# A change to a kernel

A Trainium2 kernel in raw Bass. Each change is traced through the code before it is run; then its result is given, and at the end why.

## The inputs

From the reference program:

~~~python
kernel_name = 'mk_adj_resnorm_d2_adj_64_ac3c1c'
~~~

The reference program's inputs, by name, type and shape:

~~~text
x: float32 [4096, 64]
adj: float32 [4096, 4096]
L0_gnn_W1: float32 [64, 64]
L0_gnn_wih1: float32 [192, 64]
L0_gnn_whh1: float32 [192, 64]
L0_gnn_bih1: float32 [192]
L0_gnn_bhh1: float32 [192]
L0_gnn_W2: float32 [64, 64]
L0_gnn_wih2: float32 [192, 64]
L0_gnn_whh2: float32 [192, 64]
L0_gnn_bih2: float32 [192]
L0_gnn_bhh2: float32 [192]
L1_gnn_weight: float32 [64, 64]
L1_gnn_bias: float32 [64]
~~~

## The kernel

This version passes the check below. Parts that the changes do not touch are left out, as marked.

~~~python
from contextlib import ExitStack
import concourse.bass as bass
from concourse import mybir
F32 = mybir.dt.float32
BF16 = mybir.dt.bfloat16
F16 = mybir.dt.float16
U8 = mybir.dt.uint8
U16 = mybir.dt.uint16
I32 = mybir.dt.int32
ALU = mybir.AluOpType
ACT = mybir.ActivationFunctionType
AX_X = mybir.AxisListType.X
P = 128
N = 4096
D = 64
CW = 512
NCH = N // CW
KT = CW // P
NT = N // P
NP = NT // 2
NQ = NT // 4
PW = 2 * CW
QW = 4 * CW
SLOTS = 8
NEIGH = 100
BIG = 128
CODE_SHIFT = 27
EXP_ONE = 1 << 23
EPS = 1e-5
RSUMS = NT - 2
SET_POOL = 13
ACC_READY = 4
P1_GATES, P1_SIG, P1_T, P1_TANH, P1_H, P1_RELU, P1_NODE, P1_OUT = 0, 1, 2, 3, 4, 5, 5, 6
P2_GATES, P2_SIG, P2_T, P2_TANH, P2_H, P2_RELU, P2_NODE = 1, 2, 3, 4, 5, 6, 7
P2_SQUARE, P2_NORM, P2_X1T, P2_SUP, P2_SPLIT, P2_CENTER = 8, 9, 11, 12, 14, 15
BLOCKS = {0: 0, 2: 1, 4: 2, 6: 3, 8: 4, 10: 5, 12: 6, 13: 7}
LAST_ACT = [(6, 0), (6, 2), (6, 4), (6, 6), (7, 0), (7, 2), (7, 1), (7, 3), (7, 4), (7, 6)]
LAST_DVE = [(6, 7), (6, 1), (6, 3), (6, 5), (7, 5), (7, 7)]
LAST_ACT_STEPS, LAST_DVE_STEPS = [1, 3, 5, 7, 9, 12], [1, 6, 10, 12]
def build(nc, adj_t, x_t, w1, w2, wih1_t, whh1_t, wih2_t, whh2_t, bih1, bhh1, bih2, bhh2,
          weight_t, bias, out, h_dram):
    with ExitStack() as ctx:
        def sb(name, shape, dt):
            return ctx.enter_context(nc.sbuf_tensor(name, shape, dt))
        def sem(name):
            return ctx.enter_context(nc.semaphore(name))
        codes = sb("codes", [P, NCH * NT * CW], U8)
        x_t_sb = codes[0:D, (NCH - 1) * NT * CW:].bitcast(F32)
        stream = sb("stream", [P, SLOTS, PW], F32)
        s_in = sb("s_in", [P, NT * D], F32)
        x1b = s_in
        s_mid = sb("s_mid", [P, NT * D], F32)
        end = s_mid[:, :].rearrange("p (r k d) -> p r k d", k=KT, d=D)
        y, ysq, o_n = end[:, 0:4], end[:, 4:6], end[:, 6:8]
        shared = sb("shared", [P, NCH * CW], F32)
        out_acc = shared[:, :]
# ... lines 57 to 72 left out
        var = sb("var", [P, 4, KT], F32)
        rstd = sb("rstd", [P, 4, KT], F32)
        mhalf = sb("mhalf", [P, KT], F32)
        sup = sb("sup", [P, KT, 2, D], F16)
        w_rz = [sb(f"w_rz{i}", [P, P], F32) for i in range(2)]
        w_n = [sb(f"w_n{i}", [P, P], F32) for i in range(2)]
        w12 = sb("w12", [P, D], F32)
        b_i = sb("b_i", [P, 2], F32)
        b_h = sb("b_h", [P, 2], F32)
        b_rz = sb("b_rz", [P, 2], F32)
        b_n = sb("b_n", [P, 2], F32)
        w_t = sb("w_t", [P, D], F32)
        ones_f = sb("ones_f", [D, P], F32)
        w_max = sb("w_max", [P, 4], F32)
# ... lines 87 to 95 left out
        code_bias = sb("code_bias", [P, 1], F32)
        m_acc, rz_ps, n_ps, spare_ps = [
            ctx.enter_context(nc.psum_tensor(f"bank{i}", [P, CW], F32)) for i in range(4)]
        node_ps = rz_ps
        cnt = [ctx.enter_context(nc.psum_tensor(f"wide{i}", [P, PW], F32)) for i in range(2)]
        out_ps = [cnt[0][:, 0:CW], cnt[1][:, 0:CW], cnt[0][:, CW:PW], cnt[1][:, CW:PW]]
        end_ps = out_ps + [spare_ps, m_acc, n_ps, rz_ps]
        def acc_part(b, part):
            return out_acc[:, b * CW:(b + 1) * CW].rearrange("p (t h d) -> p t h d", h=2, d=D)[
                :, :, part, :]
        def last_w(c, b):
            at = b * NT * CW + (c - (NCH - 2)) * 2 * KT * CW
            return codes[:, at:at + 2 * KT * CW].bitcast(BF16)
        def nodes(ps):
            return ps[:, 0:KT * D].rearrange("p (k d) -> p k d", d=D)
        x_first, x_rest, consts_loaded = sem("x_first"), sem("x_rest"), sem("consts_loaded")
        adj_in = [sem(f"adj_in{i}") for i in range(SLOTS)]
        pair_used, mask_made, rsum_made = sem("pair_used"), sem("mask_made"), sem("rsum_made")
        cnt_done, codes_made = sem("cnt_done"), sem("codes_made")
        xw_done, xw_copied = sem("xw_done"), sem("xw_copied")
        high_copied, low_copied, m_ready = sem("high_copied"), sem("low_copied"), sem("m_ready")
        state_in, rz_done, gates_done = sem("state_in"), sem("rz_done"), sem("gates_done")
        rz_made = sem("rz_made")
        t_made, n_made, d_made, h_made = sem("t_made"), sem("n_made"), sem("d_made"), sem("h_made")
        h_stored, node_done, s_mid_made = sem("h_stored"), sem("node_done"), sem("s_mid_made")
        x_c_in, sq_made, sums_of_sq = sem("x_c_in"), sem("sq_made"), sem("sums_of_sq")
        var_made, rstd_made, x1_made = sem("var_made"), sem("rstd_made"), sem("x1_made")
        xb_made, centred, x1b_made = sem("xb_made"), sem("centred"), sem("x1b_made")
        x1t_done, x1t_copied = sem("x1t_done"), sem("x1t_copied")
        sup_done, sup_high, sup_made = sem("sup_done"), sem("sup_high"), sem("sup_made")
        wexp_made = [sem(f"wexp_made{i}") for i in range(2)]
        last_by_act, last_by_dve = sem("last_by_act"), sem("last_by_dve")
        block_done, acc_added = sem("block_done"), sem("acc_added")
        parts_summed, base_made = sem("parts_summed"), sem("base_made")
        half_made, y_made, o_made = sem("half_made"), sem("y_made"), sem("o_made")
        out_stored = [sem(f"out_stored{i}") for i in range(2)]
        set_pool, set_dve, scale_made = sem("set_pool"), sem("set_dve"), sem("scale_made")
        w_max_made, bound_done = sem("w_max_made"), sem("bound_done")
        w_s_done, w_s_made = sem("w_s_done"), sem("w_s_made")
        block = ctx.enter_context(nc.Block())
        @block.sync
        def _(sp):
            def slot_free(freed, with_mask):
                sp.wait_ge(pair_used, freed)
                if with_mask:
                    sp.wait_ge(mask_made, freed)
            def load(q, src):
                sp.dma_start(stream[:, q % SLOTS, :], src).then_inc(adj_in[q % SLOTS], 16)
            def state(g, src):
                if g is not None:
                    sp.wait_ge(d_made, g)
                sp.dma_start(mx[D:P, :], src).then_inc(state_in, 16)
            def pass1(ic, first):
                for q in range(NP):
                    if not first or q >= SLOTS:
                        slot_free(ic * NP + q - SLOTS + 1, True)
                    if q == NP - 1:
                        state(None if first else 3 * ic - 2, x_t[:, bass.ts(ic, CW)])
                    load(q, adj_t[ic, NP - 1 - q])
                    if first and q == 1:
                        sp.dma_start(x_t_sb[:, 0:N - CW], x_t[:, 0:N - CW]).then_inc(x_rest, 16)
            def pass2(ic, first):
                for q in range(NP):
                    slot_free((NCH + ic) * NP + q - SLOTS + 1, first and q < SLOTS)
                    if q == NP - 1:
                        sp.wait_ge(h_stored, 16 * (ic + 1))
                        state(3 * (NCH + ic) - 2, h_dram[:, bass.ts(ic, CW)])
                        if not first:
                            sp.wait_ge(node_done, NCH + ic)
                        sp.dma_start(h_c[0:D, :], x_t[:, bass.ts(ic, CW)]).then_inc(x_c_in, 16)
                    load(q, adj_t[ic, q])
            sp.dma_start(x_t_sb[:, N - CW:N], x_t[:, N - CW:N]).then_inc(x_first, 16)
            sp.dma_start(w12[0:D, :], w1).then_inc(x_first, 16)
            pass1(0, True)
            with sp.Fori(1, NCH) as ic:
                pass1(ic, False)
            pass2(0, True)
            with sp.Fori(1, NCH) as ic:
                pass2(ic, False)
            for b in range(NCH):
                sp.wait_ge(o_made, b + 1)
                sp.dma_start(out[b], o_n[:, b % 2]).then_inc(out_stored[b % 2], 16)
            for i in range(2):
                sp.wait_ge(out_stored[i], 16 * (NCH // 2))
            sp.wait_ge(h_stored, 16 * NCH)
        @block.tensor
        def _(pe):
            def x_w1(u):
                if u == 0:
                    pe.wait_ge(x_first, 32)
                if u == 1:
                    pe.wait_ge(x_rest, 16)
                if u >= 2:
                    pe.wait_ge(xw_copied, u - 1)
                c = NCH - 1 - u
                for k in range(KT):
                    last = nc.tensor.matmul((rz_ps, n_ps)[u % 2][:, k * D:(k + 1) * D],
                                            x_t_sb[:, (c * KT + k) * P:(c * KT + k + 1) * P],
                                            w12[0:D, :], start=True, stop=True)
                last.then_inc(xw_done, 1)
            def product(ic, q, pair, s, npass):
                pe.wait_ge(adj_in[q % SLOTS],
                           16 * ((ic + npass * NCH) * (NP // SLOTS) + q // SLOTS + 1))
                for u in range(2):
                    t = 2 * pair + u
                    last = nc.tensor.matmul(m_acc[D * u:D * (u + 1), :], s[:, t * D:(t + 1) * D],
                                            stream[:, q % SLOTS, u * CW:(u + 1) * CW],
                                            start=(q == 0), stop=(q == NP - 1))
                last.then_inc(pair_used, 1)
            def counts(ic, qd, early):
                r = qd % 2
                pe.wait_ge(mask_made, ic * NP + 2 * qd + 2)
                m = [masks[:, r * QW + u * CW:r * QW + (u + 1) * CW] for u in range(4)]
                s = [rsums[:, r * QW + u * CW:r * QW + (u + 1) * CW] for u in range(4)]
# ... lines 210 to 212 left out
                for u in (3, 2, 1, 0):
                    if not early and u % 2:
                        pe.wait_ge(codes_made, 2 * (ic * NQ + qd) - (1 if u == 3 else 0))
                    to = cnt[u // 2][:, (u % 2) * CW:(u % 2 + 1) * CW]
                    last = nc.tensor.matmul(to, tri[:, :], m[u], start=True, stop=s[u] is None)
                    if s[u] is not None:
                        last = nc.tensor.matmul(to, neg_ones[:, :], s[u], start=False, stop=True)
                last.then_inc(cnt_done, 1)
            def gates(g, layer, free):
                pe.wait_ge(m_ready, g + 1)
                pe.wait_ge(state_in, 16 * (g + 1))
                for f in free:
                    pe.wait_ge(*f)
                nc.tensor.matmul(rz_ps[:, :], w_rz[layer][:, :], mx[:, :], start=True, stop=True)\
                    .then_inc(rz_done, 1)
                nc.tensor.matmul(n_ps[:, :], w_n[layer][:, :], mx[:, :], start=True, stop=True)\
                    .then_inc(gates_done, 1)
            def node(g, layer):
                pe.wait_ge(h_made, g + 1)
                if layer:
                    pe.wait_ge(x_c_in, 16 * (g - NCH + 1))
                lo, rhs = (D, w12) if layer == 0 else (0, centre)
                for k in range(KT):
                    last = nc.tensor.matmul(node_ps[:, k * D:(k + 1) * D],
                                            h_c[lo:P, k * P:(k + 1) * P], rhs[lo:P, :],
                                            start=True, stop=True)
                last.then_inc(node_done, 1)
            def x1_turn(c):
                pe.wait_ge(x1_made, c + 1)
                for k in range(KT):
                    last = nc.tensor.matmul(node_ps[0:D, k * P:(k + 1) * P], x1[:, k, :],
                                            ident[:, :], start=True, stop=True)
                last.then_inc(x1t_done, 1)
            def support(c):
                pe.wait_ge(x1t_copied, c + 1)
                for k in range(KT):
                    last = nc.tensor.matmul(node_ps[:, k * D:(k + 1) * D],
                                            x1_t[:, k * P:(k + 1) * P], w_s[:, :],
                                            start=True, stop=True)
                last.then_inc(sup_done, 1)
            def share(to, w, start, stop):
                for t in range(KT):
                    for k in range(KT):
                        last = nc.tensor.matmul(to[:, t * P:(t + 1) * P],
                                                w[:, k * CW + t * P:k * CW + (t + 1) * P],
                                                sup[:, k, :, :], start=start and t + k == 0,
                                                stop=stop and t + k == 2 * KT - 2)
                return last
            def product_block(c, b):
                if b == 0:
                    pe.wait_ge(sup_made, c + 1)
                pe.wait_ge(wexp_made[b % 2], c * (NCH // 2) + b // 2 + 1)
                pe.wait_ge(acc_added, c * NCH + b - 3 + ACC_READY)
                share(out_ps[b % 4], wexp[:, b % 2, :], True, True).then_inc(block_done, 1)
            def last_block(c, b, to, start, stop):
                if (c, b) in LAST_ACT:
                    pe.wait_ge(last_by_act, LAST_ACT.index((c, b)) + 1)
                else:
                    pe.wait_ge(last_by_dve, LAST_DVE.index((c, b)) + 1)
                return share(to, last_w(c, b), start, stop)
            def m_acc_free(g):
                pe.wait_ge(high_copied, g)
                pe.wait_ge(low_copied, g)
            def pass1(ic, first, second=False):
                for qd in range(NQ):
                    if qd == 0 and not first:
                        m_acc_free(ic)
                    if first:
                        pe.wait_ge(xw_copied, qd + 1)
                    for q in (2 * qd, 2 * qd + 1):
                        product(ic, q, NP - 1 - q, s_in, 0)
                    if first and qd < NQ - 1:
                        x_w1(qd + 1)
                    if first and qd == 5:
                        pe.wait_ge(w_max_made, 1)
                        nc.tensor.matmul(spare_ps[:, 0:1], ones_f[:, :], w_max[0:D, 0:1],
                                         start=True, stop=True).then_inc(bound_done, 1)
                    if qd > 0:
                        counts(ic, qd - 1, first and qd == 1)
                    elif not first:
                        counts(ic - 1, NQ - 1, False)
                    if not first:
                        if qd == P1_GATES:
                            gates(ic - 1, 0, [] if second else
                                  [(h_made, ic - 1), (s_mid_made, ic - 1)])
                        if qd == P1_NODE:
                            node(ic - 1, 0)
            x_w1(0)
            pe.wait_ge(set_pool, SET_POOL)
            pass1(0, True)
            pe.wait_ge(scale_made, 1)
            nc.tensor.matmul(spare_ps[0:D, 0:D], w_t[0:D, :], centre_s[0:D, :], start=True,
                             stop=True).then_inc(w_s_done, 1)
            pass1(1, False, True)
            with pe.Fori(2, NCH) as ic:
                pass1(ic, False)
            def pass2(ic, deferred):
                g = NCH + ic - 1
                for q in range(NP):
                    if deferred >= 2 and q in BLOCKS:
                        product_block(ic - 2, BLOCKS[q])
                    if q == 0:
                        m_acc_free(NCH + ic)
                        if deferred == 0:
                            pe.wait_ge(s_mid_made, NCH - 1)
                    if deferred == 0 and q == NP - KT // 2:
                        pe.wait_ge(s_mid_made, NCH)
                    product(ic, q, q, s_mid, 1)
                    if deferred == 0 and q == 0:
                        counts(NCH - 1, NQ - 1, False)
                    if q == P2_GATES:
                        gates(g, 1 if deferred else 0,
                              [(h_made, g), (sup_made, ic - 1) if deferred >= 2 else
                               (s_mid_made, NCH - 1 + deferred)])
                    if q == P2_NODE:
                        node(g, 1 if deferred else 0)
                    if deferred:
                        if q == P2_X1T:
                            x1_turn(ic - 1)
                        if q == P2_SUP:
                            support(ic - 1)
            pass2(0, 0)
            pass2(1, 1)
            pe.wait_ge(codes_made, 2 * NCH * NQ)
            with pe.Fori(2, NCH - 1) as ic:
                pass2(ic, 2)
            pass2(NCH - 1, 3)
            c, g = NCH - 2, 2 * NCH - 1
            pe.wait_ge(sup_made, c + 1)
            last_block(c, 7, spare_ps, True, True).then_inc(block_done, 1)
            gates(g, 1, [(h_made, g)])
            for b in range(4):
                pe.wait_ge(acc_added, c * NCH + b - 3 + ACC_READY)
                last_block(c, b, end_ps[b], True, False)
            m_acc_free(g + 1)
            last_block(c, 5, end_ps[5], True, False)
            pe.wait_ge(acc_added, c * NCH + 1 + ACC_READY)
            last_block(c, 4, end_ps[4], True, False)
            pe.wait_ge(t_made, 2 * (g + 1))
            last_block(c, 6, end_ps[6], True, False)
            node(g, 1)
            x1_turn(NCH - 1)
            support(NCH - 1)
            pe.wait_ge(sup_made, NCH)
            for b in range(NCH):
                last_block(NCH - 1, b, end_ps[b], b == NCH - 1, True).then_inc(block_done, 1)
        @block.scalar
        def _(act):
            act.dma_start(w12[D:P, :], w2).then_inc(consts_loaded, 16)
            for half in range(2):
                act.dma_start(w_t[half * D:(half + 1) * D, :], weight_t).then_inc(consts_loaded, 16)
            act.wait_ge(set_pool, SET_POOL)
            for i, (wih, whh, bi, bh) in enumerate(((wih1_t, whh1_t, bih1, bhh1),
                                                    (wih2_t, whh2_t, bih2, bhh2))):
                act.dma_start(w_rz[i][0:D, :], wih[:, 0:P]).then_inc(consts_loaded, 16)
                act.dma_start(w_rz[i][D:P, :], whh[:, 0:P]).then_inc(consts_loaded, 16)
                act.dma_start(w_n[i][0:D, D:P], wih[:, P:3 * D]).then_inc(consts_loaded, 16)
                act.dma_start(w_n[i][D:P, 0:D], whh[:, P:3 * D]).then_inc(consts_loaded, 16)
                act.dma_start(b_i[:, i:i + 1], bi[0:P, :]).then_inc(consts_loaded, 16)
                act.dma_start(b_h[:, i:i + 1], bh[0:P, :]).then_inc(consts_loaded, 16)
                act.dma_start(b_n[0:D, i:i + 1], bh[P:3 * D, :]).then_inc(consts_loaded, 16)
                act.dma_start(b_n[D:P, i:i + 1], bi[P:3 * D, :]).then_inc(consts_loaded, 16)
            act.dma_start(bias_b[:, :, :], bias).then_inc(consts_loaded, 16)
            def code(ic, qd):
                act.wait_ge(cnt_done, ic * NQ + qd + 1)
                for w in (1, 0):
                    at = (NQ - 1 - qd) * QW + w * PW
                    nc.scalar.activation(codes[:, bass.ds(ic * (NT * CW) + at, PW)], cnt[w][:, :],
                                         ACT.Relu, bias=code_bias[:, :]).then_inc(codes_made, 1)
            def high(g, first):
                act.wait_ge(pair_used, (g + 1) * NP)
                if not first:
                    act.wait_ge(m_ready, g)
                nc.scalar.activation(m_high, m_acc[D:P, :], ACT.Copy).then_inc(high_copied, 1)
            def sigmoids(g, layer, first):
                act.wait_ge(rz_done, g + 1)
                if not first:
                    act.wait_ge(d_made, 3 * g)
                nc.scalar.activation(rz[:, :], rz_ps[:, :], ACT.Sigmoid,
                                     bias=b_rz[:, layer:layer + 1]).then_inc(rz_made, 1)
            def tanh(g, layer):
                act.wait_ge(t_made, 2 * (g + 1))
                nc.scalar.activation(n_g, t_n, ACT.Tanh,
                                     bias=b_n[D:P, layer:layer + 1]).then_inc(n_made, 1)
            def relu(g, first, stored=None, store_to=None):
                act.wait_ge(d_made, 3 * (g + 1))
                if not first:
                    act.wait_ge(node_done, g)
                if stored is not None:
                    act.wait_ge(h_stored, stored)
                nc.scalar.activation(h_c[D:P, :], t_n, ACT.Relu).then_inc(h_made, 1)
                if store_to is not None:
                    act.wait_ge(h_made, g + 1)
                    act.dma_start(store_to, h_c[D:P, :]).then_inc(h_stored, 16)
            def square(c, first):
                act.wait_ge(node_done, NCH + c + 1)
                if not first:
                    act.wait_ge(sums_of_sq, c)
                nc.scalar.activation(sq[:, :, :], nodes(node_ps), ACT.Square).then_inc(sq_made, 1)
            def x1_turned(c):
                act.wait_ge(x1t_done, c + 1)
                nc.scalar.activation(x1_t, node_ps[0:D, :], ACT.Copy).then_inc(x1t_copied, 1)
            def split_high(c, first):
                act.wait_ge(sup_done, c + 1)
                if not first and c < NCH - 1:
                    act.wait_ge(block_done, c * NCH)
                nc.scalar.activation(sup[:, :, 0, :], nodes(node_ps), ACT.Copy)\
                    .then_inc(sup_high, 1)
            def expand(c, b, early=False):
                if not early:
                    act.wait_ge(block_done, c * NCH + b - 1)
                nc.scalar.activation(wexp[:, b % 2, :].bitcast(U16),
                                     codes[:, bass.ds(c * (KT * CW) + b * NT * CW, KT * CW)],
                                     ACT.Copy, scale=float(P)).then_inc(wexp_made[0], 1)
            def expand_last(n):
                c, b = LAST_ACT[n]
                at = c * KT * CW + b * NT * CW
                nc.scalar.activation(last_w(c, b).bitcast(U16), codes[:, at:at + KT * CW],
                                     ACT.Copy, scale=float(P)).then_inc(last_by_act, 1)
            def pass1(ic, first, second=False):
                for qd in range(NQ):
                    if not first and qd == 0:
                        high(ic - 1, second)
                        code(ic - 1, NQ - 2)
                    elif not first and qd == 1:
                        code(ic - 1, NQ - 1)
                    elif qd > 1:
                        code(ic, qd - 2)
                    if not first:
                        if qd == P1_SIG:
                            sigmoids(ic - 1, 0, second)
                        if qd == P1_TANH:
                            tanh(ic - 1, 0)
                        if qd == P1_RELU:
                            relu(ic - 1, second, None if second else 16 * (ic - 1),
                                 h_dram[:, bass.ts(ic - 1, CW)])
            pass1(0, True)
            act.wait_ge(set_dve, 3)
            pass1(1, False, True)
            with act.Fori(2, NCH) as ic:
                pass1(ic, False)
            def pass2(ic, deferred):
                g = NCH + ic - 1
                layer = 1 if deferred else 0
                for q in range(NP):
                    if q == 0:
                        high(g, False)
                        if deferred == 0:
                            code(NCH - 1, NQ - 2)
                            code(NCH - 1, NQ - 1)
                    if q == P2_SIG:
                        sigmoids(g, layer, False)
                    if q == P2_TANH:
                        tanh(g, layer)
                    if q == P2_RELU:
                        if deferred == 0:
                            relu(g, False, 16 * (NCH - 1), h_dram[:, bass.ts(NCH - 1, CW)])
                        else:
                            relu(g, False, 16 * NCH if deferred == 1 else None)
                    if deferred:
                        if q == P2_SQUARE:
                            square(ic - 1, deferred == 1)
                        if q == P2_X1T:
                            x1_turned(ic - 1)
                        if q == P2_SPLIT:
                            split_high(ic - 1, deferred == 1)
                    if deferred >= 2 and q in BLOCKS and BLOCKS[q] % 2 and BLOCKS[q] < NCH - 1:
                        expand(ic - 2, BLOCKS[q] + 1)
                    if deferred == 3 and q in LAST_ACT_STEPS:
                        expand_last(LAST_ACT_STEPS.index(q))
                if deferred in (1, 2):
                    expand(ic - 1, 0, deferred == 1)
            pass2(0, 0)
            pass2(1, 1)
            with act.Fori(2, NCH - 1) as ic:
                pass2(ic, 2)
            pass2(NCH - 1, 3)
            g = 2 * NCH - 1
            high(g, False)
            sigmoids(g, 1, False)
            expand_last(6)
            tanh(g, 1)
            expand_last(7)
            relu(g, False)
            square(NCH - 1, False)
            expand_last(8)
            x1_turned(NCH - 1)
            split_high(NCH - 1, False)
            expand_last(9)
            for i in range(NCH + 2):
                if i < NCH:
                    act.wait_ge(y_made, i + 1)
                    if i >= 2:
                        act.wait_ge(sums_of_sq, NCH + i - 1)
                    nc.scalar.activation(ysq[:, i % 2], y[:, i % 4], ACT.Square)\
                        .then_inc(sq_made, 1)
                if i >= 2:
                    b = i - 2
                    act.wait_ge(rstd_made, NCH + b + 1)
                    if b >= 2:
                        act.wait_ge(out_stored[b % 2], 16 * (b // 2))
                    for k in range(KT):
                        last = nc.scalar.activation(o_n[:, b % 2, k, :], y[:, b % 4, k, :],
                                                    ACT.Copy, scale=rstd[:, b % 4, k:k + 1])
                    last.then_inc(o_made, 1)
        @block.gpsimd
        def _(pool):
            for i in range(2):
                nc.gpsimd.memset(w_n[i][:, :], 0.0).then_inc(set_pool, 1)
            nc.gpsimd.memset(ident[:, :], 0.0).then_inc(set_pool, 1)
            nc.gpsimd.memset(tri[:, :], -1.0).then_inc(set_pool, 1)
            nc.gpsimd.memset(neg_ones[:, :], -1.0).then_inc(set_pool, 1)
            nc.gpsimd.memset(code_bias[:, :], float(NEIGH - BIG)).then_inc(set_pool, 1)
            nc.gpsimd.memset(mhalf[:, :], -0.5).then_inc(set_pool, 1)
            nc.gpsimd.memset(centre[:, :], -1.0 / D).then_inc(set_pool, 1)
            pool.wait_ge(set_pool, 8)
            nc.gpsimd.affine_select(out=ident[:, :], in_=ident[:, :], compare_op=ALU.not_equal,
                                    fill=1.0, base=0, pattern=[[-1, P]],
                                    channel_multiplier=1).then_inc(set_pool, 1)
            nc.gpsimd.affine_select(out=tri[:, :], in_=tri[:, :], compare_op=ALU.is_gt, fill=0.0,
                                    base=0, pattern=[[-1, P]], channel_multiplier=1)\
                .then_inc(set_pool, 1)
            pool.wait_ge(set_pool, 10)
            nc.gpsimd.affine_select(out=tri[:, :], in_=tri[:, :], compare_op=ALU.not_equal,
                                    fill=float(BIG), base=0, pattern=[[-1, P]],
                                    channel_multiplier=1).then_inc(set_pool, 1)
            nc.gpsimd.memset(stat[:, :, :], 0.0).then_inc(set_pool, 1)
            nc.gpsimd.memset(ones_f[:, :], 1.0).then_inc(set_pool, 1)
            pool.wait_ge(cnt_done, NCH * NQ)
            pool.wait_ge(rsum_made, NCH * RSUMS)
            nc.gpsimd.memset(out_acc, 0.0).then_inc(acc_added, ACC_READY)
            def to_rstd(c, r):
                pool.wait_ge(var_made, c + 1)
                nc.gpsimd.tensor_tensor(rstd[:, r, :], var[:, r, :], mhalf[:, :], ALU.pow)\
                    .then_inc(rstd_made, 1)
            def add_bias(c):
                pool.wait_ge(x1_made, c + 1)
                nc.gpsimd.tensor_tensor(xb[:, :, :], x1[:, :, :], bias_b[:, :, :], ALU.add)\
                    .then_inc(xb_made, 1)
            to_rstd(0, 0)
            add_bias(0)
            with pool.Fori(1, NCH - 1) as c:
                to_rstd(c, 0)
                pool.wait_ge(x1b_made, c)
                add_bias(c)
            for b in range(NCH):
                pool.wait_ge(acc_added, (NCH - 2) * NCH + (b == NCH - 1) + ACC_READY)
                nc.gpsimd.tensor_tensor(acc_part(b, 0), acc_part(b, 0), acc_part(b, 1), ALU.add)\
                    .then_inc(parts_summed, 1)
            to_rstd(NCH - 1, 0)
            pool.wait_ge(x1b_made, NCH - 1)
            add_bias(NCH - 1)
            for b in range(NCH):
                to_rstd(NCH + b, b % 4)
        @block.vector
        def _(dve):
            def xw_copy(u):
                c = NCH - 1 - u
                dve.wait_ge(xw_done, u + 1)
                nc.vector.tensor_copy(s_in[:, c * KT * D:(c + 1) * KT * D],
                                      (rz_ps, n_ps)[u % 2][:, 0:KT * D]).then_inc(xw_copied, 1)
            def weight_max():
                dve.wait_ge(consts_loaded, 16 * 20)
                nc.vector.tensor_reduce(w_max[:, 0:1], w_t[:, :], AX_X, ALU.max,
                                        apply_absolute_value=True).then_inc(w_max_made, 1)
            def constants():
                dve.wait_ge(bound_done, 1)
# ... lines 580 to 597 left out
                nc.vector.tensor_scalar(centre_s[:, :], centre[:, :], w_max[:, 3:4], 2.0 ** 7,
                                        ALU.mult, ALU.mult).then_inc(scale_made, 1)
                nc.vector.tensor_scalar(unscale[:, :], w_max[:, 2:3], 2.0 ** (CODE_SHIFT - 7),
                                        None, ALU.mult).then_inc(set_dve, 1)
            def mask(ic, q, early):
                dve.wait_ge(adj_in[q % SLOTS], 16 * (ic * (NP // SLOTS) + q // SLOTS + 1))
                if not early and q % 2 == 0:
                    dve.wait_ge(cnt_done, ic * NQ + q // 2 - 1)
                at = (q // 2 % 2) * QW + (1 - q % 2) * PW
                nc.vector.tensor_scalar(masks[:, at:at + PW], stream[:, q % SLOTS, :],
                                        0.0, None, ALU.not_equal).then_inc(mask_made, 1)
            def running_sums(ic, qd):
# ... lines 610 to 619 left out
                for k, (to, a, c) in enumerate(steps):
                    if qd or k:
                        dve.wait_ge(rsum_made, n + k)
                    if k == (1 if qd else 0):
                        dve.wait_ge(mask_made, ic * NP + 2 * qd + 2)
                    nc.vector.tensor_tensor(to, a, c, ALU.add).then_inc(rsum_made, 1)
            def low(g, first):
                dve.wait_ge(pair_used, (g + 1) * NP)
                if not first:
                    dve.wait_ge(gates_done, g)
                nc.vector.tensor_copy(mx[0:D, :], m_acc[0:D, :]).then_inc(low_copied, 1)
            def add_halves(g):
                dve.wait_ge(low_copied, g + 1)
                dve.wait_ge(high_copied, g + 1)
                nc.vector.tensor_tensor(mx[0:D, :], mx[0:D, :], m_high, ALU.add)\
                    .then_inc(m_ready, 1)
            def n_input(g, layer, first):
                dve.wait_ge(rz_made, g + 1)
                dve.wait_ge(gates_done, g + 1)
                if not first:
                    dve.wait_ge(h_made, g)
                nc.vector.scalar_tensor_tensor(t_n, n_ps[0:D, :], b_n[0:D, layer:layer + 1],
                                               rz[0:D, :], ALU.add, ALU.mult).then_inc(t_made, 1)
                dve.wait_ge(t_made, 2 * g + 1)
                nc.vector.tensor_tensor(t_n, t_n, n_ps[D:P, :], ALU.add).then_inc(t_made, 1)
            def new_h(g):
                dve.wait_ge(n_made, g + 1)
                nc.vector.tensor_tensor(t_n, mx[D:P, :], n_g, ALU.subtract).then_inc(d_made, 1)
                dve.wait_ge(d_made, 3 * g + 1)
                nc.vector.tensor_tensor(t_n, t_n, rz[D:P, :], ALU.mult).then_inc(d_made, 1)
                dve.wait_ge(d_made, 3 * g + 2)
                nc.vector.tensor_tensor(t_n, t_n, n_g, ALU.add).then_inc(d_made, 1)
            def to_s_mid(c):
                dve.wait_ge(node_done, c + 1)
                nc.vector.tensor_copy(s_mid[:, bass.ts(c, KT * D)], node_ps[:, 0:KT * D])\
                    .then_inc(s_mid_made, 1)
            def pass1(ic, first, second=False):
                for qd in range(NQ):
                    for q in (2 * qd, 2 * qd + 1):
                        mask(ic, q, first and qd < 2)
                        if not first and q == 0:
                            add_halves(ic - 1)
                    if qd == NQ - 1:
                        low(ic, first)
                    if first and qd < NQ - 1:
                        xw_copy(qd + 1)
                    running_sums(ic, qd)
                    if first and qd == 4:
                        weight_max()
                    if first and qd == 6:
                        constants()
                    if not first:
                        if qd == P1_T:
                            n_input(ic - 1, 0, second)
                        if qd == P1_H:
                            new_h(ic - 1)
                        if qd == P1_OUT:
                            to_s_mid(ic - 1)
# ... lines 678 to 684 left out
            def sum_squares(n, r, src):
                dve.wait_ge(sq_made, n + 1)
                nc.vector.tensor_reduce(stat[:, r, :], src, AX_X, ALU.add).then_inc(sums_of_sq, 1)
            def add_eps(n, r):
                dve.wait_ge(sums_of_sq, n + 1)
                nc.vector.tensor_scalar(var[:, r, :], stat[:, r, :], 1.0 / D, EPS,
                                        ALU.mult, ALU.add).then_inc(var_made, 1)
            def variance(n, r, src):
                sum_squares(n, r, src)
                add_eps(n, r)
            def norm(c, first):
                variance(c, 0, sq[:, :, :])
                dve.wait_ge(rstd_made, c + 1)
                if not first:
                    dve.wait_ge(xb_made, c)
                    dve.wait_ge(x1t_done, c)
                nc.vector.tensor_tensor(x1[:, :, :], nodes(node_ps),
                                        rstd[:, 0, :].unsqueeze(2).to_broadcast([P, KT, D]),
                                        ALU.mult).then_inc(x1_made, 1)
            def centre_x1b(c):
                dve.wait_ge(xb_made, c + 1)
                nc.vector.tensor_reduce(stat[:, 1, :], xb[:, :, :], AX_X, ALU.add)\
                    .then_inc(centred, 1)
                dve.wait_ge(centred, 2 * c + 1)
                nc.vector.tensor_scalar(stat[:, 2, :], stat[:, 1, :], -1.0 / D, None, ALU.mult)\
                    .then_inc(centred, 1)
                dve.wait_ge(centred, 2 * c + 2)
                nc.vector.tensor_tensor(
                    x1b[:, bass.ts(c, KT * D)].rearrange("p (k d) -> p k d", d=D), xb[:, :, :],
                    stat[:, 2, :].unsqueeze(2).to_broadcast([P, KT, D]), ALU.add)\
                    .then_inc(x1b_made, 1)
            def split_low(c):
                dve.wait_ge(sup_high, c + 1)
                nc.vector.tensor_tensor(sup[:, :, 1, :], nodes(node_ps), sup[:, :, 0, :],
                                        ALU.subtract).then_inc(sup_made, 1)
            def expand(c, b):
                nc.vector.tensor_scalar(wexp[:, b % 2, :].bitcast(U16),
                                        codes[:, bass.ds(c * (KT * CW) + b * NT * CW, KT * CW)],
                                        float(P), None, ALU.mult).then_inc(wexp_made[1], 1)
            def expand_last(n):
                c, b = LAST_DVE[n]
                at = c * KT * CW + b * NT * CW
                nc.vector.tensor_scalar(last_w(c, b).bitcast(U16), codes[:, at:at + KT * CW],
                                        float(P), None, ALU.mult).then_inc(last_by_dve, 1)
            def accumulate(c, b):
                dve.wait_ge(block_done, c * NCH + b + 1)
                at = out_acc[:, b * CW:(b + 1) * CW]
                nc.vector.tensor_tensor(at, out_ps[b % 4], at, ALU.add).then_inc(acc_added, 1)
            def pass2(ic, deferred):
                g = NCH + ic - 1
                layer = 1 if deferred else 0
                for q in range(NP):
                    if q == 0:
                        if deferred:
                            low(g, False)
                        add_halves(g)
                    if q == P2_T:
                        n_input(g, layer, False)
                    if q == P2_H:
                        new_h(g)
                    if deferred == 0 and q == P2_NODE:
                        to_s_mid(NCH - 1)
                    if deferred and q == P2_NORM:
                        norm(ic - 1, deferred == 1)
                    if deferred and q == P2_SPLIT:
                        split_low(ic - 1)
                    if deferred and q == P2_CENTER:
                        centre_x1b(ic - 1)
                    if deferred >= 2 and q in BLOCKS:
                        if BLOCKS[q] % 2 == 0:
                            expand(ic - 2, BLOCKS[q] + 1)
                        accumulate(ic - 2, BLOCKS[q])
                    if deferred == 3 and q in LAST_DVE_STEPS:
                        expand_last(LAST_DVE_STEPS.index(q))
                if deferred == 1:
                    dve.wait_ge(acc_added, ACC_READY)
            pass2(0, 0)
            pass2(1, 1)
# ... lines 763 to 765 left out
            def x1b_nodes(b):
                return x1b[:, b * KT * D:(b + 1) * KT * D].rearrange("p (k d) -> p k d", d=D)
            def base(b):
                dve.wait_ge(parts_summed, b + 1)
                dve.wait_ge(x1b_made, b + 1)
                nc.vector.scalar_tensor_tensor(x1b_nodes(b), acc_part(b, 0), unscale[:, 0:1],
                                               x1b_nodes(b), ALU.mult, ALU.add)\
                    .then_inc(base_made, 1)
            g = 2 * NCH - 1
            low(g, False)
            add_halves(g)
            dve.wait_ge(block_done, (NCH - 2) * NCH + 1)
            at = out_acc[:, (NCH - 1) * CW:NCH * CW]
            nc.vector.tensor_tensor(at, spare_ps[:, :], at, ALU.add).then_inc(acc_added, 1)
            base(0)
            n_input(g, 1, False)
# ... lines 782 to 787 left out
            base(3)
            dve.wait_ge(rstd_made, NCH)
            nc.vector.tensor_tensor(x1[:, :, :], nodes(node_ps),
                                    rstd[:, 0, :].unsqueeze(2).to_broadcast([P, KT, D]),
                                    ALU.mult).then_inc(x1_made, 1)
            for b in (4, 5, 6):
                base(b)
            split_low(NCH - 1)
            centre_x1b(NCH - 1)
            base(7)
            def end_part(b, part):
                return end_ps[b][:, :].rearrange("p (t h d) -> p t h d", h=2, d=D)[:, :, part, :]
            for i in range(NCH + 1):
                if i < NCH:
                    dve.wait_ge(block_done, (NCH - 2) * NCH + i + 2)
                    dve.wait_ge(base_made, NCH)
                    nc.vector.scalar_tensor_tensor(x1b_nodes(i), end_part(i, 0), unscale[:, 0:1],
                                                   x1b_nodes(i), ALU.mult, ALU.add)\
                        .then_inc(half_made, 1)
                if i >= 1:
                    sum_squares(NCH + i - 1, (i - 1) % 4, ysq[:, (i - 1) % 2])
                if i < NCH:
                    dve.wait_ge(half_made, i + 1)
                    if i >= 4:
                        dve.wait_ge(o_made, i - 3)
                    nc.vector.scalar_tensor_tensor(y[:, i % 4], end_part(i, 1), unscale[:, 0:1],
                                                   x1b_nodes(i), ALU.mult, ALU.add)\
                        .then_inc(y_made, 1)
                if i >= 1:
                    add_eps(NCH + i - 1, (i - 1) % 4)
def kernel(x, adj, L0_gnn_W1, L0_gnn_wih1, L0_gnn_whh1, L0_gnn_bih1, L0_gnn_bhh1, L0_gnn_W2,
           L0_gnn_wih2, L0_gnn_whh2, L0_gnn_bih2, L0_gnn_bhh2, L1_gnn_weight, L1_gnn_bias):
    import numpy as np
    import concourse.bacc as bacc
    from concourse.bass_utils import run_bass_kernel_spmd
    adj_t = np.ascontiguousarray(
        np.asarray(adj).reshape(NCH, CW, NP, 2, P).transpose(0, 2, 4, 3, 1)).reshape(NCH, NP, P, PW)
    arrays = {
        "adj_t": adj_t,
        "x_t": np.ascontiguousarray(np.asarray(x).T),
        "w1": np.ascontiguousarray(L0_gnn_W1),
        "w2": np.ascontiguousarray(L0_gnn_W2),
        "wih1_t": np.ascontiguousarray(np.asarray(L0_gnn_wih1).T),
        "whh1_t": np.ascontiguousarray(np.asarray(L0_gnn_whh1).T),
        "wih2_t": np.ascontiguousarray(np.asarray(L0_gnn_wih2).T),
        "whh2_t": np.ascontiguousarray(np.asarray(L0_gnn_whh2).T),
        "bih1": np.ascontiguousarray(L0_gnn_bih1).reshape(3 * D, 1),
        "bhh1": np.ascontiguousarray(L0_gnn_bhh1).reshape(3 * D, 1),
        "bih2": np.ascontiguousarray(L0_gnn_bih2).reshape(3 * D, 1),
        "bhh2": np.ascontiguousarray(L0_gnn_bhh2).reshape(3 * D, 1),
        "weight_t": np.ascontiguousarray(np.asarray(L1_gnn_weight).T),
        "bias": np.ascontiguousarray(L1_gnn_bias).reshape(1, D),
    }
    nc = bacc.Bacc("TRN2", target_bir_lowering=False, num_devices=1, dynamic_dma_scratch_size=1024)
    aps = {name: nc.dram_tensor(f"in_{name}", a.shape, mybir.dt.from_np(a.dtype),
                                kind="ExternalInput").ap() for name, a in arrays.items()}
    out = nc.dram_tensor("out_nodes", (N, D), F32, kind="ExternalOutput").ap()
    h_dram = nc.dram_tensor("h_dram", (D, N), F32, kind="Internal").ap()
    aps["bias"] = aps["bias"].unsqueeze(1).to_broadcast([P, KT, D])
    build(nc, out=out.rearrange("(c k p) d -> c p k d", k=KT, p=P), h_dram=h_dram, **aps)
    r = run_bass_kernel_spmd(nc, [{f"in_{name}": a for name, a in arrays.items()}], core_ids=[0])
    return r.results[0]["out_nodes"]
~~~

## The check

Each version is built for the chip and then run in the instruction-level simulator with its race detector on. The run must end, and the outputs must be finite and agree with the reference within bounds. A version can fail by a data race, a semaphore race, a deadlock, NaN or inf, wrong values, a read of memory that it has not written, or a refusal by the build. The simulator fills memory that was never written with NaN and refuses most reads of bytes that still belong to an earlier tile.

## Change 1, to the kernel above

~~~diff
--- before.py
+++ after.py
@@ -344,14 +344,14 @@
             for b in range(4):
                 pe.wait_ge(acc_added, c * NCH + b - 3 + ACC_READY)
                 last_block(c, b, end_ps[b], True, False)
+            node(g, 1)
+            pe.wait_ge(acc_added, c * NCH + 1 + ACC_READY)
+            last_block(c, 4, end_ps[4], True, False)
             m_acc_free(g + 1)
             last_block(c, 5, end_ps[5], True, False)
-            pe.wait_ge(acc_added, c * NCH + 1 + ACC_READY)
-            last_block(c, 4, end_ps[4], True, False)
+            x1_turn(NCH - 1)
             pe.wait_ge(t_made, 2 * (g + 1))
             last_block(c, 6, end_ps[6], True, False)
-            node(g, 1)
-            x1_turn(NCH - 1)
             support(NCH - 1)
             pe.wait_ge(sup_made, NCH)
             for b in range(NCH):
@@ -476,8 +476,9 @@
                             x1_turned(ic - 1)
                         if q == P2_SPLIT:
                             split_high(ic - 1, deferred == 1)
-                    if deferred >= 2 and q in BLOCKS and BLOCKS[q] % 2 and BLOCKS[q] < NCH - 1:
-                        expand(ic - 2, BLOCKS[q] + 1)
+                    b = BLOCKS.get(q + 1, 0)
+                    if deferred >= 2 and b % 2 and b < NCH - 1:
+                        expand(ic - 2, b + 1)
                     if deferred == 3 and q in LAST_ACT_STEPS:
                         expand_last(LAST_ACT_STEPS.index(q))
                 if deferred in (1, 2):
@@ -499,15 +500,15 @@
             x1_turned(NCH - 1)
             split_high(NCH - 1, False)
             expand_last(9)
-            for i in range(NCH + 2):
+            for i in range(NCH):
                 if i < NCH:
                     act.wait_ge(y_made, i + 1)
                     if i >= 2:
                         act.wait_ge(sums_of_sq, NCH + i - 1)
                     nc.scalar.activation(ysq[:, i % 2], y[:, i % 4], ACT.Square)\
                         .then_inc(sq_made, 1)
-                if i >= 2:
-                    b = i - 2
+                b = i - 3
+                if 0 <= b < NCH - 3:
                     act.wait_ge(rstd_made, NCH + b + 1)
                     if b >= 2:
                         act.wait_ge(out_stored[b % 2], 16 * (b // 2))
@@ -815,6 +816,12 @@
                         .then_inc(y_made, 1)
                 if i >= 1:
                     add_eps(NCH + i - 1, (i - 1) % 4)
+            for b in range(NCH - 3, NCH):
+                dve.wait_ge(rstd_made, NCH + b + 1)
+                dve.wait_ge(out_stored[b % 2], 16 * (b // 2))
+                nc.vector.tensor_tensor(o_n[:, b % 2], y[:, b % 4],
+                                        rstd[:, b % 4, :].unsqueeze(2).to_broadcast([P, KT, D]),
+                                        ALU.mult).then_inc(o_made, 1)
 def kernel(x, adj, L0_gnn_W1, L0_gnn_wih1, L0_gnn_whh1, L0_gnn_bih1, L0_gnn_bhh1, L0_gnn_W2,
            L0_gnn_wih2, L0_gnn_whh2, L0_gnn_bih2, L0_gnn_bhh2, L1_gnn_weight, L1_gnn_bias):
     import numpy as np
~~~

### Trace

**Step 1. The hunks.**
- Hunk 1, PE tail: for g=15, c=6, `node(g, 1)` moves before blocks 4 and 5, block 4 moves before block 5, and `x1_turn(NCH - 1)` moves before block 6. Touches rz_ps (node_ps), spare_ps, m_acc, n_ps; semaphores node_done, x1t_done, acc_added, t_made.
- Hunk 2, ACT pass2: `b = BLOCKS.get(q + 1, 0)` moves `expand(ic - 2, b + 1)` one step earlier. Touches wexp[:,0], block_done, wexp_made[0].
- Hunk 3, ACT tail: the loop runs 8 trips and scales only b=0..4, with b=i-3. Touches y, rstd, o_n, o_made.
- Hunk 4, DVE tail: a new loop scales b=5..7 by `tensor_tensor`, waiting on rstd_made and out_stored and incrementing o_made.

**Step 2. Hunk 1, node before blocks 4 to 6: can PE block for ever?** `node(15, 1)` waits for h_made 16 and x_c_in 128. ACT reaches `relu(g)` through high, sigmoids, expand_last(6), tanh and expand_last(7); none of these needs blocks 4 to 6. The DVE side waits for block_done 49, which is block (6,7) in spare_ps, issued before the gates. `base(0)` needs parts_summed 1, and Pool gives that at acc_added 52. Blocks 0..3 wait for at most 6*8+3-3+4=52, which the pass2 accumulations plus the initial 4 supply. `new_h(g)` presumably sits in the lines left out (782 to 787); nothing is assumed beyond that. No printed wait closes a cycle.

**Step 3. Hunk 1, the banks.** node writes rz_ps. Its last reader is sigmoids(15): rz_made leads to n_input, d_made 48 and h_made 16, so node is ordered after it. x1_turn rewrites rz_ps[0:D] after x1_made 8. That multiply read the nodes itself, and it follows rstd_made 8, which descends from square's sq_made. Block 4 keeps its wait for acc_added 53, given by the DVE instruction that reads spare_ps. Block 5 keeps `m_acc_free(16)`, and block 6 keeps t_made 32 for n_ps. Each open group has a bank to itself, so no start flag clears another's bits.

**Step 4. Hunk 1, sup.** `split_high(7)` has no block_done wait, since c is not below 7. It waits for sup_done 8 from `support(NCH - 1)`, which is still after blocks 0..6. The Trainium skill's TensorE page says matmuls complete in program order, so the reads of sup by block 6 have finished. With x1_turn earlier, ACT may copy x1_t while block 6 runs; block 6 reads only sup and codes. The aliases of x1_t lie in lines left out.

**Step 5. Hunk 2, which steps fire?** Keys of BLOCKS are 0,2,4,6,8,10,12,13. q=1 gives b=1, q=5 gives 3, q=9 gives 5, and q=12 gives 7, which fails `b < NCH - 1`. q=3, 7 and 11 give even values. So blocks 2, 4 and 6 are expanded at q=1, 5 and 9, three times per pass as before, in the same order.

**Step 6. Hunk 2, hazards.** expand(c,2) waits for block_done 8c+1, so block 0 has left wexp[:,0]. expand(c,4) waits for 8c+3, expand(c,6) for 8c+5: each covers the slot's previous reader. For a cycle: block 0 is at PE q=0, ahead of gates at q=1, and its expansion ended ACT's previous pass. Block 2 at PE q=4 needs the expansion made at ACT q=1. Block 4 at PE q=8 lies behind node at q=7, which needs relu at ACT q=6, ahead of ACT q=9. SP waits for d_made only before the load at q=15. For ic=7, expand_last(0) now follows expand(5,2) on ACT and writes codes of c=0 and 1, which are spent.

**Step 7. Hunk 3, trips by hand.** ACT i=3: y_made 4, sums_of_sq 10, square 3 (sq_made 12), then b=0 after rstd_made 9, giving o_made 1. DVE i=4 takes sq_made 12 and then waits for o_made 1: supplied. ACT i=4 squares y4, then scales b=1; DVE i=5 waits for o_made 2: supplied. Last: DVE i=7 waits for o_made 4, b=3 at ACT i=6, and ACT i=6 needs y_made 7, whose writer needed o_made 3 from ACT i=5. ACT i=7 squares y7 and scales b=4 after rstd_made 13. The pipeline does not stall.

**Step 8. Hunk 3, reuse of rstd.** to_rstd(12,0) overwrites the slot of b=0; add_eps(12) is at DVE i=5, after its o_made 2 wait. to_rstd(15,3) follows add_eps(15) at i=8, with o_made 4 already seen by DVE at i=7, so b=3 has been read. Ordered.

**Step 9. Hunk 4, operands.** `o_n[:, b % 2]` and `y[:, b % 4]` are [P, KT, D] in SBUF, and rstd is broadcast as in `norm`. y5..y7 were written by DVE itself at i=5..7, and `rstd_made` 14..16 descends from `add_eps`, a later DVE instruction than `y_made`. Legal and written. The out_stored waits are 32 on [1] for b=5, 48 on [0] for b=6 and 48 on [1] for b=7; each names the previous store of that slot.

**Step 10. Hunk 4, who meets each value of o_made?** ACT adds 1..5 for b=0..4, and DVE adds three more for b=5..7. SP runs `sp.wait_ge(o_made, b + 1)` and then stores `o_n[:, b % 2]`; for b=4 it waits for 5. Is DVE's first increment ordered after ACT's fifth? DVE before b=5 waits for:
- sq_made 16, from square 7, which ACT issues ahead of scaling b=4;
- rstd_made 14, from Pool, after DVE's own add_eps(13);
- out_stored[1] at 32, the stores of outputs 1 and 3, reached with o_made at 4.

None depends on ACT's four `activation` calls for b=4. After square 7 ACT still has those four to run, while DVE has one reduce, add_eps(15) and the b=5 multiply. With o_made at 4, either increment can make it 5.

**Step 11. Consequence.** If DVE's b=5 increment comes first, SP's wait for 5 is met while o_n[:,0] still holds output 2 or is being written by ACT, and `out[4]` is stored from it. The store's read and ACT's writes are then unordered too, so a data race follows from the same fault. DVE's b=6 wait for out_stored[0] at 48 could pass on that premature store and does not repair the order. Other split work in this kernel uses a semaphore per engine (`wexp_made[0]`/`[1]`, `last_by_act`/`last_by_dve`); `o_made` is shared. `acc_added` has two writers, but DVE waits for Pool's 4 before its first increment.

**Step 12. Weighing.** Hunks 1 and 2 and the ACT pipeline hold in the printed lines. The fault is the unordered pair of increments on o_made, present in the structure whatever the timing. A detector should meet it at SP's wait for 5, before the dependent store of o_n[:,0] appears as a data race or as wrong values. The forecast is a semaphore race, with a data race as the second candidate.

Verdict before the run: it fails with a semaphore race (chance of passing: 6 in 100).

### Result

The version failed with a semaphore race.

~~~text
SemaphoreRace: DVE (I-3396) increments semaphore 156:o_made from 5 to 6 and is not ordered after SP (I-456)'s wait for it >= 5, which can be met by Activation (I-2419) (incremented it to 5) and also by this update: on hardware the wait may pass after either.
~~~

## Trying a fix

Step 10 found it: SP's wait I-456 for `o_made` >= 5 can be met by ACT's I-2419 or by DVE's I-3396, the b=5 `tensor_tensor` (5 to 6). A repair can put DVE's first increment after ACT's fifth; one DVE wait ahead of the new loop does so.

~~~diff
--- before.py
+++ after.py
@@ -817,4 +817,5 @@
                 if i >= 1:
                     add_eps(NCH + i - 1, (i - 1) % 4)
+            dve.wait_ge(o_made, NCH - 3)
             for b in range(NCH - 3, NCH):
                 dve.wait_ge(rstd_made, NCH + b + 1)
~~~

DVE's three increments now follow all five that SP's wait for 5 counts, so they are safe for it. ACT's b=4 needs y_made 8, rstd_made 13 and out_stored[0] at 32, all given before the new wait, so no cycle forms. SP's later waits count DVE's increments, made in sequence. The remaining risk is a second fault in hunks 1 or 2, or one resting on lines left out, hidden so far by this message. Chance of passing: 90 in 100.

The patched version passed the check.

The pass confirms that the message is gone; the patched version was not run on a chip. Of the three waits named for ACT's b=4, only `y_made` 8 is sure to be given before the new wait; `rstd_made` 13 comes from Pool and `out_stored[0]` at 32 from SP's stores, and neither depends on anything behind that wait, so there is still no cycle. One DVE wait cures the fault and keeps every hunk of the change. It gives up the overlap of DVE's b=5 multiply with ACT's scaling of b=4, which touch different slots of `o_n`. No other printed place needs mending. Hunks 1 and 2 passed as part of the whole; no run tested either alone.

## Why change 1 failed

An increment that a wait did not count is safe when it is ordered after the wait, or after the increments that the wait counted; DVE's first increment was neither. The skill's architecture page adds that engines run in parallel and synchronize only through semaphores. Before the change ACT alone wrote `o_made`. A chip could store `out[4]` from `o_n[:, 0]` while it holds output 2 or a part of output 4 (not run).

The trace in hindsight. The cause was reached. Step 10 decided it and holds: DVE's three waits were listed and none depends on ACT's scaling of b=4. Recounted: `sq_made` 16, `rstd_made` 14, `out_stored[1]` 32, `block_done` 49, `acc_added` 52 and 53, expansions at q=1, 5 and 9. Step 2 rests on a `new_h` call likely in left-out lines, and step 4 leaves the aliases of `x1_t` open. Step 11's data race has the same cause: once DVE waits for ACT's fifth increment, SP's store of output 4 comes after ACT has written it.

To carry over. When part of a stage moves to a second engine that increments the same semaphore, take the waiter's value at the handover and check that the new engine's first increment is ordered after the old engine's increments that this wait counts, or after the wait itself. A semaphore for each engine is another way, if the waiter then waits on the right one. Waits on earlier products of the old engine, such as its squares, do not give that order.
